# A change to a kernel

A Trainium2 kernel in raw Bass. Each change is traced through the code before it is run; then its result is given, and at the end why.

## The inputs

From the reference program:

~~~python
kernel_name = 'mk_decoder_postln_d1_seqx_r4_3c1b0a'
~~~

The reference program's inputs, by name, type and shape:

~~~text
x: float32 [16, 256, 256]
ctx_1024: float32 [16, 256, 256]
L0_attn_Wq: float32 [256, 256]
L0_attn_bq: float32 [256]
L0_attn_Wk: float32 [256, 256]
L0_attn_bk: float32 [256]
L0_attn_Wv: float32 [256, 256]
L0_attn_bv: float32 [256]
L0_attn_Wo: float32 [256, 256]
L0_attn_bo: float32 [256]
L0_xattn_in_proj_w: float32 [768, 256]
L0_xattn_in_proj_b: float32 [768]
L0_xattn_out_proj_w: float32 [256, 256]
L0_xattn_out_proj_b: float32 [256]
L0_ffn_router_weight: float32 [32, 256]
L0_ffn_router_bias: float32 [32]
L0_ffn_gate_w: float32 [32, 128, 256]
L0_ffn_up_w: float32 [32, 128, 256]
L0_ffn_down_w: float32 [32, 256, 128]
L0_ffn_shared_gate_w: float32 [256, 256]
L0_ffn_shared_up_w: float32 [256, 256]
L0_ffn_shared_down_w: float32 [256, 256]
~~~

## The kernel

This version passes the check below. Parts that the changes do not touch are left out, as marked.

~~~python
import numpy as np
import concourse.bass as bass
from concourse import mybir
from contextlib import ExitStack
P = 128
D = 256
DK = D // P
S = 256
T = S // P
H, HD = 16, 16
CH = 64
NP = H // 2
E, EI = 32, 128
GRP, GE = 4, E // 4
TOPK, TOPG = 4, 2
SH = 256
ROUTE_SCALE = 2.5
LN_EPS = 1e-5
BIG = 1e30
RW = D + 2
UNROLL = 8
ROWS = 16
YS = 4
FT = 2
STEPS = 8
WORD = 6
VW = 2 * 2 * HD
SEMAPHORES = (
    "a_gb", "a_hg", "a_k", "a_pT", "a_pr", "a_prT", "a_q", "a_sc", "a_sh", "a_tanh", "a_v",
    "a_vo", "a_x2T", "a_xbT", "a_yb", "a_z", "g_iota", "g_own", "g_row", "g_rs1", "g_rs2", "g_xc", "g_xc2", "ld_base", "ld_cT",
    "ld_const", "ld_w", "ld_we", "ld_x", "ld_xT", "p_av1", "p_av2", "p_down", "p_gu", "p_hbT", "p_k",
    "p_out2", "p_pT", "p_prT", "p_q", "p_r", "p_rank", "p_router", "p_s1", "p_s2", "p_setup", "p_shin",
    "p_shout", "p_tab", "p_v", "p_vo", "p_x1T", "p_x2T", "p_xbT", "p_z", "st_base", "st_row",
    "v_acc", "v_const", "v_hb", "v_hb1", "v_hbT", "v_hs", "v_idx", "v_key", "v_msel", "v_mx", "v_mxh", "v_nblk", "v_o",
    "v_onehot", "v_own", "v_pT", "v_pre1", "v_pre2", "v_r", "v_rd", "v_rep", "v_row", "v_setup", "v_sh",
    "v_tab", "v_th", "v_ve1", "v_ve2", "v_x1", "v_x1T", "v_x2", "v_zrow", "st_zrow",
    "a_norm", "g_frs", "g_sum", "v_fve", "v_nmr", "v_sum", *(f"{n}{u}" for n in ("ld_f", "st_out") for u in range(STEPS)),
    *(f"ld_row{u}" for u in range(ROWS)), *(f"st_y{u}" for u in range(YS)))
def shapes(nseq):
    n = nseq * S
    blocks = n * TOPK // P + E
    blocks = -(-blocks // UNROLL) * UNROLL
    return n, P + n, blocks
def constants(nseq):
    n, region, blocks = shapes(nseq)
    p = np.arange(P)
    table = blocks + UNROLL
    parts = [
        np.eye(P),
        (p[:, None] < p[None, :]),
        np.ones((P, P)),
        (p[:, None] // HD % 2 == np.arange(2)[None]),
        (p[:, None] // CH == (np.arange(VW) // (2 * HD) + np.arange(VW) // HD)[None] % 2),
        np.tile(np.arange(E) * region + P + 1.0, (P, 1)),
        (p[:, None] <= np.arange(E)[None]),
        np.tile(np.arange(table), (P, 1)),
        p[:, None],
        n * TOPK + np.arange(blocks)[None, :] * P + p[:, None],
    ]
    at, out = 0, {}
    for name, a in zip(("ident", "before", "ones", "headmask", "ownkeys", "region", "upto", "blockno", "part", "nowhere"), parts):
        out[name] = (at, a.shape[1])
        at += a.shape[1]
    return out, np.concatenate([a.astype(np.float32) for a in parts], axis=1)
def build(nc, d, out):
    F32, I32 = mybir.dt.float32, mybir.dt.int32
    ALU, ACT, AX = mybir.AluOpType, mybir.ActivationFunctionType, mybir.AxisListType
    nseq = d["x"].shape[0]
    N, REGION, BLOCKS = shapes(nseq)
    CC, _ = constants(nseq)
    TABLE = BLOCKS + UNROLL
    TILES = N // P
    routed = nc.dram_tensor("routed", (E * REGION, RW), F32).ap()
    y = nc.dram_tensor("y", (TOPK * N + BLOCKS * P, D), F32).ap()
    base = nc.dram_tensor("base", (N, D), F32).ap()
    ctx = ExitStack()
    with ctx:
        def sb(name, shape, dt=F32):
            return ctx.enter_context(nc.sbuf_tensor(f"{name}_tile", shape, dt))
        def sem(name):
            return ctx.enter_context(nc.semaphore(name))
        bank = [ctx.enter_context(nc.psum_tensor(f"bank{b}", [P, 512], F32)) for b in range(8)]
        const = sb("const", [P, sum(w for _, w in CC.values())])
        def c(name, rows=P):
            at, w = CC[name]
            return const[0:rows, at:at + w]
        ident = c("ident")
# ... lines 88 to 108 left out
        upto = sb("upto", [E, 1])
# ... lines 110 to 115 left out
        def sa(name, shape, dt=F32):
            return ctx_a.enter_context(nc.sbuf_tensor(f"{name}_tile", shape, dt))
# ... lines 118 to 132 left out
        prT = sa("prT", [P, T, T, P])
        xc = sa("xc", [P, T, D])
        st1 = sa("st1", [P, T, 6])
        ag1 = sa("ag1", [P, T, 2])
        ve1 = sa("ve1", [P, T])
        rs1 = sa("rs1", [P, T])
        x1 = sa("x1", [P, T, D])
        x1T = sa("x1T", [P, DK, S])
        half_neg = sa("half_neg", [P, T])
        qT = sa("qT", [P, DK, S])
        kM = sa("kM", [P, DK, S // CH, 2, CH])
        vM = sa("vM", [P, T, NP, VW])
        mxh = sa("mxh", [P, 4, T, 2, 2])
        sh = sa("sh", [P, 4, T, 4 * CH])
        pT = sa("pT", [P, T, NP, P])
        rden = sa("rden", [P, DK * S])
        oT = sa("oT", [P, DK, S])
        xc2 = sa("xc2", [P, T, D])
        st2 = sa("st2", [P, T, 6])
        ag2 = sa("ag2", [P, T, 2])
        ve2 = sa("ve2", [P, T])
        rs2 = sa("rs2", [P, T])
        row = sa("row", [P, TOPK, T, RW])
        x2 = sa("x2", [P, T, D])
        x2T = sa("x2T", [P, DK, S])
        hs = sa("hs", [P, DK, S])
        hsT = sa("hsT", [P, DK, S])
        acc_sb = sa("acc_sb", [P, T, D])
        sc = sa("sc", [P, T, E])
        sfc = sa("sfc", [P, T, E])
        g8 = sa("g8", [P, T, GRP, 8])
# ... lines 164 to 202 left out
        SEM = {name: sem(name) for name in SEMAPHORES}
        def after(e, semaphore, value):
            if value > 0:
                e.wait_ge(semaphore, value)
        class Own:
            def __init__(self, e, name):
                self.e, self.name, self.n = e, name, 0
            def __call__(self, ins):
                self.n += 1
                ins.then_inc(SEM[self.name], 1)
                self.e.wait_ge(SEM[self.name], self.n)
        def number(turn, u):
            return turn * UNROLL + u
        def experts(e, turn):
            out = []
            for j in range(2):
                w = e.value_load(words[0:1, bass.ds(turn, 1), j], min_val=0, max_val=E ** WORD - 1)
                out += [w // E ** v % E for v in range(WORD)]
            return out
        blk = ctx.enter_context(nc.Block())
        def turns():
            for t in range(nseq + 3):
                yield [t - part if 0 <= t - part < nseq else None for part in range(4)]
        def transpose(e, o, i):
            return e.transpose(o, i, ident)
# ... lines 228 to 266 left out
        def pe_vo(e, i):
            e.wait_ge(SEM["a_z"], i + 1)
            for t in range(T):
                for k in range(DK):
                    m = e.matmul(bank[0][:, t * D:(t + 1) * D], xT[:, k, t * P:(t + 1) * P], g_vo[:, k, :],
                                 start=k == 0, stop=k == DK - 1)
            m.then_inc(SEM["p_vo"], 1)
        def pe_scores1(e, i):
            e.wait_ge(SEM["a_z"], i + 1)
            e.wait_ge(SEM["v_r"], i + 1)
            for t in range(T):
                for k in range(DK):
                    m = e.matmul(bank[1][:, t * S:(t + 1) * S], zT[:, k, t * P:(t + 1) * P], xT[:, k, :],
                                 start=k == 0, stop=k == DK - 1)
            m.then_inc(SEM["p_s1"], 1)
        def pe_prT(e, i):
            e.wait_ge(SEM["a_pr"], i + 1)
            e.wait_ge(SEM["a_vo"], i + 1)
            for t in range(T):
                for u in range(T):
                    m = transpose(e, bank[0][:, (t * T + u) * P:(t * T + u + 1) * P], pr[:, t, u * P:(u + 1) * P])
            m.then_inc(SEM["p_prT"], 1)
        def pe_av1(e, i):
            e.wait_ge(SEM["a_prT"], i + 1)
            for t in range(T):
                for u in range(T):
                    m = e.matmul(bank[1][:, t * D:(t + 1) * D], prT[:, t, u, :], vo[:, u, :],
                                 start=u == 0, stop=u == T - 1)
            m.then_inc(SEM["p_av1"], 1)
        def pe_x1T(e, i):
            e.wait_ge(SEM["v_x1"], i + 1)
            for k in range(DK):
                for t in range(T):
                    m = transpose(e, bank[0][:, k * S + t * P:k * S + (t + 1) * P], x1[:, t, k * P:(k + 1) * P])
            m.then_inc(SEM["p_x1T"], 1)
        def pe_kv(e, i):
            e.wait_ge(SEM["ld_cT"], 16 * (i + 1))
# ... lines 304 to 310 left out
            for t in range(T):
                for h in range(2):
                    for k in range(DK):
                        m = e.matmul(bank[3 + t][:, h * P:(h + 1) * P],
                                     cT[:, k, t, h:h + 2, :].rearrange("p a c -> p (a c)"),
                                     w_cross[:, k, 2, :].rearrange("p (n h d) -> p n h d", h=2, d=HD)[:, :, h, :],
                                     start=k == 0, stop=k == DK - 1)
            m.then_inc(SEM["p_v"], 1)
        def pe_q(e, i):
            e.wait_ge(SEM["v_x1T"], i + 1)
            after(e, SEM["v_pre2"], i)
            for db in range(DK):
                for k in range(DK):
                    m = e.matmul(bank[5][:, db * S:(db + 1) * S], w_cross[:, k, 0, db * P:(db + 1) * P], x1T[:, k, :],
                                 start=k == 0, stop=k == DK - 1)
            m.then_inc(SEM["p_q"], 1)
        def pe_scores2(e, i):
            e.wait_ge(SEM["a_q"], i + 1)
            e.wait_ge(SEM["a_k"], i + 1)
            e.wait_ge(SEM["a_v"], i + 1)
            for t in range(T):
                for hf in range(DK):
# ... lines 333 to 339 left out
            m.then_inc(SEM["p_s2"], 1)
        def pe_pT(e, i):
            e.wait_ge(SEM["v_sh"], T * (i + 1))
            for t in range(T):
                e.wait_ge(SEM["a_sh"], T * i + t + 1)
                for hf in range(DK):
                    for j in range(4):
                        m = transpose(e, bank[2 + 2 * t + hf][:, j * P:(j + 1) * P], sh[:, j, t, hf * P:(hf + 1) * P])
                    m.then_inc(SEM["p_pT"], 1)
        def pe_av2(e, i):
            for t in range(T):
                e.wait_ge(SEM["a_pT"], 2 * i + t + 1)
                e.wait_ge(SEM["v_pT"], 2 * i + t + 1)
                for g in range(DK):
                    for a in range(2):
                        own = slice(a * 2 * HD, (a + 1) * 2 * HD)
                        at = slice(g * S + t * P + a * CH, g * S + t * P + (a + 1) * CH)
                        for j in range(4):
                            e.matmul(bank[2][32 * j:32 * j + 32, at], vM[:, t, 4 * g + j, own],
                                     pT[:, t, 4 * g + j, a * CH:(a + 1) * CH], start=True, stop=True)
                        for j in range(4):
                            m = e.matmul(bank[3][32 * j:32 * j + 32, at], c("ownkeys")[:, own],
                                         pT[:, t, 4 * g + j, a * CH:(a + 1) * CH], start=True, stop=True)
            m.then_inc(SEM["p_av2"], 1)
        def pe_out2(e, i):
            e.wait_ge(SEM["v_o"], i + 1)
            for t in range(T):
                for k in range(DK):
                    m = e.matmul(bank[5][:, t * D:(t + 1) * D], oT[:, k, t * P:(t + 1) * P], w_cross[:, k, 3, :],
                                 start=k == 0, stop=k == DK - 1)
            m.then_inc(SEM["p_out2"], 1)
        def pe_x2T(e, i):
            e.wait_ge(SEM["v_x2"], i + 1)
            after(e, SEM["v_key"], i)
            for k in range(DK):
                for t in range(T):
                    m = transpose(e, bank[6][:, k * S + t * P:k * S + (t + 1) * P], x2[:, t, k * P:(k + 1) * P])
            m.then_inc(SEM["p_x2T"], 1)
        def pe_router(e, i):
            e.wait_ge(SEM["a_x2T"], i + 1)
            after(e, SEM["v_acc"], i)
            e.wait_ge(SEM["ld_w"], 16 * 3)
            for t in range(T):
                for k in range(DK):
                    m = e.matmul(bank[7][:, t * E:(t + 1) * E], x2T[:, k, t * P:(t + 1) * P], w_router[:, k, :],
                                 start=k == 0, stop=k == DK - 1)
            m.then_inc(SEM["p_router"], 1)
        def pe_shared_in(e, i):
            for h in range(2):
                if h == 1:
                    e.wait_ge(SEM["a_sc"], i + 1)
                for b in range(DK):
                    for k in range(DK):
                        m = e.matmul(bank[6 + h][:, b * S:(b + 1) * S],
                                     w_shared_in[:, k, h * SH + b * P:h * SH + (b + 1) * P], x2T[:, k, :],
                                     start=k == 0, stop=k == DK - 1)
                m.then_inc(SEM["p_shin"], 1)
        def pe_shared_out(e, i):
            e.wait_ge(SEM["v_hs"], i + 1)
            for t in range(T):
                for k in range(DK):
                    m = e.matmul(bank[7][:, t * D:(t + 1) * D], hsT[:, k, t * P:(t + 1) * P], w_shared_out[:, k, :],
                                 start=k == 0, stop=k == DK - 1)
            m.then_inc(SEM["p_shout"], 1)
        def pe_rank(e, i):
            e.wait_ge(SEM["v_msel"], i + 1)
            f = lambda a: a[:, :, :].rearrange("p t x -> p (t x)")
            e.matmul(bank[6][:, 0:T * E], c("before"), f(msel), start=True, stop=False)
            m = e.matmul(bank[6][:, 0:T * E], c("ones"), f(macc), start=False, stop=True)
            m.then_inc(SEM["p_rank"], 1)
        def pe_tables(e):
            e.wait_ge(SEM["v_key"], nseq)
            e.wait_ge(SEM["v_acc"], nseq)
            e.matmul(bank[7][0:E, 0:1], macc[:, 0, :], c("ones")[:, 0:1], start=True, stop=True)\
                .then_inc(SEM["p_tab"], 1)
            e.wait_ge(SEM["v_nblk"], 1)
            e.matmul(bank[7][0:E, 1:2], c("upto", E), nblk[:, :], start=True, stop=True).then_inc(SEM["p_tab"], 1)
            e.wait_ge(SEM["v_onehot"], 1)
            e.matmul(bank[5][0:1, 0:TABLE], counts[:, :], onehot[:, :], start=True, stop=True)
            e.matmul(bank[6][0:1, 0:TABLE], c("ones", E)[:, 0:1], past[:, :], start=True, stop=True)
            e.matmul(bank[6][0:1, TABLE:2 * TABLE], nblk[:, :], past[:, :], start=True, stop=True)\
                .then_inc(SEM["p_tab"], 1)
            e.wait_ge(SEM["v_tab"], 1)
            e.matmul(bank[5][:, 0:BLOCKS], c("ones", 1), tab[:, 3, 0:BLOCKS], start=True, stop=True)\
                .then_inc(SEM["p_tab"], 1)
        def pe_xbT(e, b, u):
            n = number(b, u)
            e.wait_ge(SEM[f"ld_row{n % ROWS}"], 16 * (n // ROWS + 1))
            after(e, SEM["a_xbT"], n - 1)
            for k in range(DK):
                m = transpose(e, bank[u % 2][:, k * P:(k + 1) * P], rowsb[n % ROWS][:, k * P:(k + 1) * P])
            m.then_inc(SEM["p_xbT"], 1)
        def pe_gu(e, b, u, w):
            n = number(b, u)
            e.wait_ge(SEM["a_xbT"], n + 1)
            after(e, SEM["v_hb"], n - 1)
            for k in range(DK):
                m = e.matmul(bank[2 + u % 2][:, 0:2 * EI], xbT[u % 2][:, k * P:(k + 1) * P],
                             w_flat[:, bass.ds(w * 3 * D + k * D, D)], start=k == 0, stop=k == DK - 1)
            m.then_inc(SEM["p_gu"], 1)
        def pe_hbT(e, b, u):
            n = number(b, u)
            e.wait_ge(SEM["v_hb"], n + 1)
            transpose(e, bank[4 + u % 2][:, 0:P], hb[u % 2][:, :]).then_inc(SEM["p_hbT"], 1)
        def pe_down(e, b, u, w):
            n = number(b, u)
            e.wait_ge(SEM["v_hbT"], n + 1)
            after(e, SEM["a_yb"], n - 1)
            e.matmul(bank[6 + u % 2][:, 0:D], hbT[u % 2][:, :], w_flat[:, bass.ds(w * 3 * D + 2 * D, D)],
                     start=True, stop=True).then_inc(SEM["p_down"], 1)
        GROUPS = TILES // FT
        def flat(a):
            return a.rearrange("p t d -> p (t d)")
        def sync_out(e):
            for a in range(YS):
                e.wait_ge(SEM[f"st_y{a}"], 16 * BLOCKS // YS)
            for g in range(GROUPS):
                u = g % STEPS
                after(e, SEM[f"st_out{u}"], 16 * (g // STEPS))
                e.dma_start(f4[u][:, :, :, :],
                            y[0:TOPK * N, :].rearrange("(k p j) d -> p k j d", k=TOPK, p=P)
                            [:, :, g * FT:(g + 1) * FT, :]).then_inc(SEM[f"ld_f{u}"], 16)
# ... lines 462 to 477 left out
            def means(g):
                u, n = g % STEPS, g // STEPS + 1
                e.wait_ge(SEM["g_frs"], g + 1)
                e.scalar_tensor_tensor(fnmr[u][:, :], fag[u][:, :, 0], -1.0, frs[u][:, :], ALU.mult, ALU.mult)\
                    .then_inc(SEM["v_nmr"], 1)
# ... lines 483 to 488 left out
            def sums(g):
                u, n = g % STEPS, g // STEPS + 1
                if g == 0:
                    e.wait_ge(SEM["ld_base"], 16)
                e.wait_ge(SEM[f"ld_f{u}"], 16 * n)
                e.tensor_tensor(flat(f4[u][:, 2, :, :]), flat(f4[u][:, 2, :, :]), flat(f4[u][:, 3, :, :]), ALU.add)\
                    .then_inc(SEM["g_own"], 1)
                e.wait_ge(SEM["g_own"], g + 1)
                e.tensor_tensor(flat(f4[u][:, 2, :, :]), flat(f4[u][:, 2, :, :]),
                                flat(base_sb[:, g * FT:(g + 1) * FT, :]), ALU.add).then_inc(SEM["g_sum"], 1)
            def power(g):
                u, n = g % STEPS, g // STEPS + 1
                e.wait_ge(SEM["v_fve"], g + 1)
                e.tensor_tensor(frs[u][:, :], fve[u][:, :], fhalf[:, :], ALU.pow).then_inc(SEM["g_frs"], 1)
# ... lines 503 to 521 left out
        def _(e):
            pe_setup(e)
            for i0, i1, i2, i3 in turns():
# ... lines 525 to 537 left out
                    pe_scores2(e, i1)
                if i0 is not None:
                    pe_vo(e, i0)
                if i2 is not None:
                    pe_router(e, i2)
                if i0 is not None:
                    pe_prT(e, i0)
                if i1 is not None:
                    pe_pT(e, i1)
                if i0 is not None:
                    pe_av1(e, i0)
                if i1 is not None:
                    pe_av2(e, i1)
                if i2 is not None:
                    pe_shared_in(e, i2)
                if i0 is not None:
                    pe_x1T(e, i0)
                if i1 is not None:
                    pe_out2(e, i1)
                if i2 is not None:
                    pe_shared_out(e, i2)
            pe_tables(e)
            e.wait_ge(SEM["ld_we"], 16 * nseq)
            first = experts(e, 0)
            pe_xbT(e, 0, 0)
            pe_xbT(e, 0, 1)
            pe_gu(e, 0, 0, first[0])
            pe_xbT(e, 0, 2)
            pe_gu(e, 0, 1, first[1])
            pe_xbT(e, 0, 3)
            pe_gu(e, 0, 2, first[2])
            pe_hbT(e, 0, 0)
            for turn in range(BLOCKS // UNROLL):
                b = turn
                w = experts(e, turn)
                for u in range(UNROLL):
# ... lines 574 to 580 left out
                    pe_down(e, b, u, w[u])
        def copy(e, o, i, done):
            e.activation(o, i, ACT.Copy).then_inc(SEM[done], 1)
        def act_z(e, i):
            e.wait_ge(SEM["p_z"], i + 1)
            after(e, SEM["p_s1"], i)
            for k in range(DK):
                m = e.activation(zT[:, k, :], bank[0][:, k * S:(k + 1) * S], ACT.Identity, bias=g_bias[:, k, 0:1])
            m.then_inc(SEM["a_z"], 1)
        def act_kv(e, i):
            e.wait_ge(SEM["p_k"], i + 1)
            after(e, SEM["p_s2"], i)
            for k in range(DK):
                for hh in range(2):
                    places = slice(0, 4, 3) if hh == 0 else slice(1, 3)
                    m = e.activation(
                        kM[:, k, :, :, :].rearrange("p (t a) h c -> p t (a h) c", a=2)[:, :, places, :],
                        bank[2][:, k * S:(k + 1) * S].rearrange("p (t a c) -> p t a c", a=2, c=CH),
                        ACT.Identity, scale=c("headmask")[:, hh:hh + 1], bias=bk_masked[:, k, hh:hh + 1])
            m.then_inc(SEM["a_k"], 1)
            e.wait_ge(SEM["p_v"], i + 1)
            after(e, SEM["p_av2"], i)
            for t in range(T):
                for hh in range(2):
                    for a in range(2):
                        rows = slice((a ^ hh) * CH, ((a ^ hh) + 1) * CH)
                        at = (2 * a + hh) * HD
                        m = e.activation(vM[rows, t, :, at:at + HD],
                                         bank[3 + t][rows, hh * P:(hh + 1) * P].rearrange("p (n d) -> p n d", d=HD),
                                         ACT.Copy)
            m.then_inc(SEM["a_v"], 1)
        def act_vo(e, i):
            e.wait_ge(SEM["p_vo"], i + 1)
            after(e, SEM["p_av1"], i)
            copy(e, vo[:, :, :].rearrange("p t d -> p (t d)"), bank[0][:, :], "a_vo")
        def act_tanh(e, i):
            e.wait_ge(SEM["p_s1"], i + 1)
            after(e, SEM["v_th"], i)
            for t in range(T):
                e.activation(t1[:, t, :], bank[1][:, t * S:(t + 1) * S], ACT.Tanh, scale=0.5, bias=r_half[:, t:t + 1])
                m = e.activation(t2[:, t, :], bank[1][:, t * S:(t + 1) * S], ACT.Tanh, bias=r_sb[:, t:t + 1])
            m.then_inc(SEM["a_tanh"], 1)
        def act_pr(e, i):
            e.wait_ge(SEM["v_mx"], i + 1)
            after(e, SEM["p_prT"], i)
            for t in range(T):
                m = e.activation(pr[:, t, :], th[:, t, :], ACT.Exp, scale=0.1, bias=nmx[:, t:t + 1],
                                 accum_out=den[:, t:t + 1])
            m.then_inc(SEM["a_pr"], 1)
        def act_prT(e, i):
            e.wait_ge(SEM["p_prT"], i + 1)
            after(e, SEM["p_av1"], i)
            copy(e, prT[:, :, :, :].rearrange("p a b c -> p (a b c)"), bank[0][:, :], "a_prT")
        def act_q(e, i):
            e.wait_ge(SEM["p_q"], i + 1)
            after(e, SEM["p_s2"], i)
            for k in range(DK):
                m = e.activation(qT[:, k, :], bank[5][:, k * S:(k + 1) * S], ACT.Identity,
                                 bias=b_cross[:, k, 0:1])
            m.then_inc(SEM["a_q"], 1)
        def act_sh(e, i):
            for t in range(T):
                e.wait_ge(SEM["v_sh"], T * i + t + 1)
                e.activation(sh[:, :, t, :], sh[:, :, t, :], ACT.Exp, scale=HD ** -0.5).then_inc(SEM["a_sh"], 1)
        def act_pT(e, i):
            for t in range(T):
                e.wait_ge(SEM["p_pT"], 4 * i + 2 * t + 1)
                after(e, SEM["p_av2"], i)
                copy(e, pT[:, t, 0:4, :].rearrange("p a b -> p (a b)"), bank[2 + 2 * t][:, :], "a_pT")
        def act_x2T(e, i):
            e.wait_ge(SEM["p_x2T"], i + 1)
            after(e, SEM["p_shin"], T * i)
            copy(e, x2T[:, :, :].rearrange("p a b -> p (a b)"), bank[6][:, :], "a_x2T")
        def act_sc(e, i):
            e.wait_ge(SEM["p_router"], i + 1)
            after(e, SEM["v_msel"], i)
            e.activation(sc[:, :, :].rearrange("p a b -> p (a b)"), bank[7][:, 0:T * E], ACT.Tanh, scale=0.5)\
                .then_inc(SEM["a_sc"], 1)
        def act_gates(e, i):
            e.wait_ge(SEM["p_shin"], 2 * i + 1)
            after(e, SEM["v_hs"], i)
            e.activation(hs[:, :, :].rearrange("p a b -> p (a b)"), bank[6][:, :], ACT.Tanh, scale=0.5)\
                .then_inc(SEM["a_hg"], 1)
        def act_xbT(e, b, u):
            n = number(b, u)
            e.wait_ge(SEM["p_xbT"], n + 1)
            after(e, SEM["p_gu"], n - 1)
            copy(e, xbT[u % 2][:, :], bank[u % 2][:, 0:D], "a_xbT")
        def act_gb(e, b, u):
            n = number(b, u)
            e.wait_ge(SEM["p_gu"], n + 1)
            after(e, SEM["v_hb"], n - 1)
            e.activation(gb[u % 2][:, :], bank[2 + u % 2][:, 0:EI], ACT.Tanh, scale=0.5).then_inc(SEM["a_gb"], 1)
        def act_yb(e, b, u):
            n = number(b, u)
            e.wait_ge(SEM["p_down"], n + 1)
            after(e, SEM[f"st_y{n % YS}"], 16 * (n // YS))
            e.activation(yb[n % YS][:, :], bank[6 + u % 2][:, 0:D], ACT.Copy, scale=rowsb[n % ROWS][:, D:D + 1])\
                .then_inc(SEM["a_yb"], 1)
        @blk.scalar
        def _(e):
            e.wait_ge(SEM["v_setup"], 1)
            for i0, i1, i2, i3 in turns():
                if i1 is not None:
# ... lines 685 to 690 left out
                    act_x2T(e, i2)
                if i0 is not None:
                    act_tanh(e, i0)
                if i0 is not None:
                    act_vo(e, i0)
                if i0 is not None:
                    act_pr(e, i0)
                if i2 is not None:
                    act_sc(e, i2)
                if i1 is not None:
                    act_sh(e, i1)
                if i0 is not None:
                    act_prT(e, i0)
                if i1 is not None:
                    act_pT(e, i1)
                if i2 is not None:
                    act_gates(e, i2)
            e.wait_ge(SEM["v_tab"], 1)
            act_xbT(e, 0, 0)
            act_xbT(e, 0, 1)
            act_gb(e, 0, 0)
            act_xbT(e, 0, 2)
            act_gb(e, 0, 1)
            act_xbT(e, 0, 3)
            act_gb(e, 0, 2)
            for turn in range(BLOCKS // UNROLL):
                b = turn
                for u in range(UNROLL):
                    left = BLOCKS - number(b, u)
                    if left > 4:
                        act_xbT(e, b, u + 4)
# ... lines 722 to 725 left out
        def vec_r(e, i, ch):
            e.wait_ge(SEM["p_r"], i + 1)
            after(e, SEM["a_tanh"], i)
            ch(e.tensor_scalar(r_sb[:, :], bank[1][:, 0:T], c_bqbk[:, 0:1], None, ALU.add))
            e.tensor_scalar(r_half[:, :], r_sb[:, :], 0.5, None, ALU.mult)
            e.tensor_scalar(r_neg[:, :], r_sb[:, :], -1.0, None, ALU.mult).then_inc(SEM["v_r"], 1)
        def vec_th(e, i, ch):
            e.wait_ge(SEM["v_r"], i + 1)
            e.wait_ge(SEM["a_tanh"], i + 1)
            after(e, SEM["a_pr"], i)
            for t in range(T):
# ... lines 737 to 739 left out
            f = lambda a: a[:, :, :].rearrange("p a b -> p (a b)")
            e.scalar_tensor_tensor(f(th), f(t2), 1.5, f(th), ALU.mult, ALU.add).then_inc(SEM["v_th"], 1)
            e.wait_ge(SEM["v_th"], i + 1)
            ch(e.tensor_reduce(mx[:, :], th[:, :, :], AX.X, ALU.max))
            e.tensor_scalar(nmx[:, :], mx[:, :], -0.1, None, ALU.mult).then_inc(SEM["v_mx"], 1)
        def stats(e, ch, stats, aggr, ve, told, src):
            for t in range(T):
                m = e.bn_stats(stats[:, t, :], src[:, t, :])
            ch(m)
            for t in range(T):
                m = e.bn_aggr(aggr[:, t, :], stats[:, t, :])
            ch(m)
            e.tensor_scalar(ve[:, :], aggr[:, :, 1], LN_EPS, None, ALU.add).then_inc(SEM[told], 1)
        def normalize(e, src, aggr, rs, dst, done):
            for t in range(T):
                m = e.tensor_scalar(dst[:, t, :], src[:, t, :], aggr[:, t, 0:1], rs[:, t:t + 1],
                                    ALU.subtract, ALU.mult)
            m.then_inc(SEM[done], 1)
        def vec_x1(e, i, ch):
            e.wait_ge(SEM["p_av1"], i + 1)
            e.wait_ge(SEM["a_pr"], i + 1)
            e.wait_ge(SEM["g_xc"], i + 1)
            e.reciprocal(den[:, :], den[:, :]).then_inc(SEM["v_rd"], 1)
            e.wait_ge(SEM["v_rd"], i + 1)
            for t in range(T):
                m = e.scalar_tensor_tensor(xc[:, t, :], bank[1][:, t * D:(t + 1) * D], den[:, t:t + 1],
                                           xc[:, t, :], ALU.mult, ALU.add)
            m.then_inc(SEM["v_pre1"], 1)
            e.wait_ge(SEM["v_pre1"], i + 1)
            stats(e, ch, st1, ag1, ve1, "v_ve1", xc)
        def vec_norm1(e, i, ch):
            e.wait_ge(SEM["g_rs1"], i + 1)
            after(e, SEM["p_x1T"], i)
            after(e, SEM["g_xc2"], i)
            normalize(e, xc, ag1, rs1, x1, "v_x1")
        def vec_x1T(e, i, ch):
            e.wait_ge(SEM["p_x1T"], i + 1)
            after(e, SEM["p_q"], i)
            e.tensor_copy(x1T[:, :, :].rearrange("p a b -> p (a b)"), bank[0][:, :]).then_inc(SEM["v_x1T"], 1)
        def vec_sh(e, i, ch):
            after(e, SEM["p_pT"], 4 * i)
            e.wait_ge(SEM["p_s2"], i + 1)
            for t in range(T):
                cols = slice(t * 4 * CH, (t + 1) * 4 * CH)
                for j in range(4):
                    m = e.tensor_reduce(mxh[:, j, t, :, :].rearrange("p b c -> p (b c)"),
                                        bank[2 + j][:, cols].rearrange("p (a b) -> p a b", b=CH), AX.X, ALU.max)
                m.then_inc(SEM["v_mxh"], 1)
                e.wait_ge(SEM["v_mxh"], T * i + t + 1)
                for j in range(4):
                    most = mxh[:, j, t, :, :].rearrange("p b (c o) -> p (b c) o", o=1).to_broadcast([P, 4, CH])
                    m = e.tensor_tensor(sh[:, j, t, :].rearrange("p (b c) -> p b c", c=CH),
                                        bank[2 + j][:, cols].rearrange("p (a b) -> p a b", b=CH), most, ALU.subtract)
                m.then_inc(SEM["v_sh"], 1)
        def vec_pT(e, i, ch):
            for t in range(T):
                after(e, SEM["p_pT"], 4 * i + 2 * t + 2)
                after(e, SEM["p_av2"], i)
                e.tensor_copy(pT[:, t, 4:8, :].rearrange("p a b -> p (a b)"), bank[3 + 2 * t][:, :])\
                    .then_inc(SEM["v_pT"], 1)
        def vec_o(e, i, ch):
            e.wait_ge(SEM["p_av2"], i + 1)
            after(e, SEM["p_out2"], i)
            ch(e.reciprocal(rden[:, :], bank[3][:, :]))
            e.tensor_tensor(oT[:, :, :].rearrange("p a b -> p (a b)"), bank[2][:, :], rden[:, :], ALU.mult)\
                .then_inc(SEM["v_o"], 1)
        def vec_x2(e, i, ch):
            e.wait_ge(SEM["p_out2"], i + 1)
            e.wait_ge(SEM["g_xc2"], i + 1)
            f = lambda a: a[:, :, :].rearrange("p a b -> p (a b)")
            e.tensor_tensor(f(xc2), bank[5][:, :], f(xc2), ALU.add).then_inc(SEM["v_pre2"], 1)
            e.wait_ge(SEM["v_pre2"], i + 1)
            stats(e, ch, st2, ag2, ve2, "v_ve2", xc2)
        def vec_norm2(e, i, ch):
            e.wait_ge(SEM["g_rs2"], i + 1)
            after(e, SEM["p_x2T"], i)
            after(e, SEM["g_row"], i)
            after(e, SEM["v_acc"], i)
            normalize(e, xc2, ag2, rs2, x2, "v_x2")
        def vec_route(e, i, ch):
            e.wait_ge(SEM["a_sc"], i + 1)
            ch(e.tensor_scalar(sc[:, :, :], sc[:, :, :], 0.5, 0.5, ALU.mult, ALU.add))
            rb = bias_router[:, :].rearrange("p (a b) -> p a b", a=1).to_broadcast([P, T, E])
# ... lines 823 to 863 left out
        def vec_hs(e, i, ch):
            f = lambda a: a[:, :, :].rearrange("p a b -> p (a b)")
            e.wait_ge(SEM["a_hg"], i + 1)
            ch(e.scalar_tensor_tensor(f(hs), f(hs), 1.0, bank[6][:, :], ALU.add, ALU.mult))
            e.wait_ge(SEM["p_shin"], 2 * i + 2)
            after(e, SEM["p_shout"], i)
            e.tensor_tensor(f(hsT), f(hs), bank[7][:, :], ALU.mult).then_inc(SEM["v_hs"], 1)
        def vec_key(e, i, ch):
            e.wait_ge(SEM["p_rank"], i + 1)
# ... lines 873 to 893 left out
        def vec_acc(e, i, ch):
            e.wait_ge(SEM["p_shout"], i + 1)
            after(e, SEM["st_base"], 16 * i)
            for t in range(T):
                m = e.scalar_tensor_tensor(acc_sb[:, t, :], bank[7][:, t * D:(t + 1) * D], 0.5, x2[:, t, :],
                                           ALU.mult, ALU.add)
            m.then_inc(SEM["v_acc"], 1)
        def vec_tables(e, ch):
# ... lines 902 to 909 left out
            ch(e.tensor_scalar(past[:, :], c("blockno", E), upto[:, 0:1], None, ALU.is_ge))
            e.scalar_tensor_tensor(onehot[:, :], c("blockno", E), start[:, 0:1], past[:, :], ALU.is_ge, ALU.subtract)\
                .then_inc(SEM["v_onehot"], 1)
            e.wait_ge(SEM["p_tab"], 3)
            ch(e.tensor_tensor(tab[:, 0, :], c("blockno", 1), bank[6][0:1, TABLE:2 * TABLE], ALU.subtract))
# ... lines 915 to 930 left out
            e.nop().then_inc(SEM["v_tab"], 1)
            e.wait_ge(SEM["p_tab"], 4)
            ch(e.scalar_tensor_tensor(away[:, :], bank[5][:, 0:BLOCKS], c("part")[:, 0:1], c("nowhere"),
                                      ALU.is_gt, ALU.mult))
        def vec_hb(e, b, u):
            n = number(b, u)
            e.wait_ge(SEM["a_gb"], n + 1)
            e.scalar_tensor_tensor(hb1[u % 2][:, :], gb[u % 2][:, :], 1.0, bank[2 + u % 2][:, 0:EI],
                                   ALU.add, ALU.mult).then_inc(SEM["v_hb1"], 1)
            e.wait_ge(SEM["v_hb1"], n + 1)
            after(e, SEM["p_hbT"], n - 1)
            e.tensor_tensor(hb[u % 2][:, :], hb1[u % 2][:, :], bank[2 + u % 2][:, EI:2 * EI], ALU.mult)\
                .then_inc(SEM["v_hb"], 1)
        def vec_idx(e, n):
            e.wait_ge(SEM[f"ld_row{n % ROWS}"], 16 * (n // ROWS + 1))
            after(e, SEM[f"st_y{n % YS}"], 16 * ((n - ROWS) // YS + 1))
            e.tensor_tensor(idcol[n % ROWS][:, :], rowsb[n % ROWS][:, D + 1:RW].bitcast(I32), away[:, n:n + 1],
                            ALU.max).then_inc(SEM["v_idx"], 1)
        def vec_hbT(e, b, u):
            n = number(b, u)
            e.wait_ge(SEM["p_hbT"], n + 1)
            after(e, SEM["p_down"], n - 1)
            e.tensor_copy(hbT[u % 2][:, :], bank[4 + u % 2][:, 0:EI]).then_inc(SEM["v_hbT"], 1)
        @blk.vector
        def _(e):
# ... lines 956 to 970 left out
                    e.tensor_scalar(bk_masked[:, k, hh:hh + 1], c("headmask")[:, hh:hh + 1], b_cross[:, k, 1:2], None,
                                    ALU.mult)
            for k in range(DK):
                for j, b in enumerate((b_attn[:, k, 0:1], b_attn[:, k, 2:3], b_attn[:, k, 3:4])):
                    m = e.tensor_scalar(rep[:, k, j, :], c("ones"), b, None, ALU.mult)
            m.then_inc(SEM["v_rep"], 1)
            e.wait_ge(SEM["p_setup"], 1)
            e.tensor_copy(g_qk[:, :, :].rearrange("p a b -> p (a b)"), bank[0][:, :])
            e.tensor_copy(g_vo[:, :, :].rearrange("p a b -> p (a b)"), bank[1][:, :])
            e.tensor_copy(g_bias[:, :, :], bank[2][:, 0:4].rearrange("p (j k) -> p k j", j=2))
            e.tensor_copy(c_bqbk[:, :], bank[2][:, 8:9])
            e.tensor_copy(c_out[:, :, :].rearrange("p a b -> p (a b)"), bank[3][:, :]).then_inc(SEM["v_setup"], 1)
            for i0, i1, i2, i3 in turns():
                if i0 is not None:
                    vec_r(e, i0, ch)
                if i3 is not None:
                    vec_key(e, i3, ch)
                if i0 is not None:
                    vec_th(e, i0, ch)
                if i1 is not None:
                    vec_sh(e, i1, ch)
                if i2 is not None:
                    vec_route(e, i2, ch)
                if i1 is not None:
                    vec_pT(e, i1, ch)
                if i0 is not None:
                    vec_x1(e, i0, ch)
                if i1 is not None:
                    vec_o(e, i1, ch)
                if i0 is not None:
                    vec_norm1(e, i0, ch)
                if i2 is not None:
                    vec_hs(e, i2, ch)
                if i2 is not None:
                    vec_choice(e, i2, ch)
                if i0 is not None:
                    vec_x1T(e, i0, ch)
                if i1 is not None:
                    vec_x2(e, i1, ch)
                if i2 is not None:
                    vec_acc(e, i2, ch)
                if i1 is not None:
                    vec_norm2(e, i1, ch)
            vec_tables(e, ch)
            e.wait_ge(SEM["v_tab"], 1)
            for n in range(2):
                vec_idx(e, n)
# ... lines 1018 to 1030 left out
        def pool_xc(e, i):
            e.wait_ge(SEM["ld_x"], 16 * (i + 1))
            after(e, SEM["v_x1"], i)
            for t in range(T):
                m = e.tensor_tensor(xc[:, t, :], x_sb[:, t, :], c_out[:, 0, :], ALU.add)
            m.then_inc(SEM["g_xc"], 1)
        def pool_rs1(e, i):
            e.wait_ge(SEM["v_ve1"], i + 1)
            e.tensor_tensor(rs1[:, :], ve1[:, :], half_neg[:, :], ALU.pow).then_inc(SEM["g_rs1"], 1)
        def pool_rs2(e, i):
            e.wait_ge(SEM["v_ve2"], i + 1)
            e.tensor_tensor(rs2[:, :], ve2[:, :], half_neg[:, :], ALU.pow).then_inc(SEM["g_rs2"], 1)
        def pool_row(e, i):
            e.wait_ge(SEM["v_x2"], i + 1)
            after(e, SEM["st_row"], 16 * TOPK * T * i)
            for k in range(TOPK):
                m = e.tensor_copy(row[:, k, :, 0:D], x2[:, :, :])
            m.then_inc(SEM["g_row"], 1)
        def pool_xc2(e, i):
            e.wait_ge(SEM["v_x1"], i + 1)
            after(e, SEM["v_x2"], i)
            for t in range(T):
                m = e.tensor_tensor(xc2[:, t, :], x1[:, t, :], c_out[:, 1, :], ALU.add)
            m.then_inc(SEM["g_xc2"], 1)
        def pool_scatter(e, i):
            e.wait_ge(SEM["v_key"], i + 1)
            e.wait_ge(SEM["v_row"], i + 1)
            for t in range(T):
                for k in range(TOPK):
                    e.indirect_dma_start(routed, bass.IndirectOffsetOnAxis(ap=idx[:, t, k:k + 1], axis=0),
                                         row[:, k, t, :], None).then_inc(SEM["st_row"], 16)
        @blk.gpsimd
        def _(e):
            e.iota(dest_id[:, :, :], [[N, TOPK], [1, T]], base=-T, channel_multiplier=TILES).then_inc(SEM["g_iota"], 1)
            e.wait_ge(SEM["v_setup"], 1)
            e.wait_ge(SEM["v_const"], 1)
            for i0, i1, i2, i3 in turns():
# ... lines 1068 to 1094 left out
            def load_x(e, i):
                after(e, SEM["p_vo"], i)
                after(e, SEM["p_s1"], i)
                after(e, SEM["p_r"], i)
                e.dma_start(xT[:, :, :], d["xT"][bass.ds(i, 1), :, :].rearrange("a p (k s) -> p (a k) s", k=DK))\
                    .then_inc(SEM["ld_xT"], 16)
                after(e, SEM["g_xc"], i)
                e.dma_start(x_sb[:, :, :], d["x"][bass.ds(i, 1), :, :].rearrange("a (t p) d -> p (a t) d", p=P))\
                    .then_inc(SEM["ld_x"], 16)
            def load_c(e, i):
                after(e, SEM["p_v"], i)
                e.dma_start(cT[:, :, :, :, :].rearrange("p k t a s -> p (k t a s)"),
                            d["ctxT"][bass.ds(i, 1), :, :].rearrange("a p s -> p (a s)"))\
                    .then_inc(SEM["ld_cT"], 16)
            def store_acc(e, i):
                e.wait_ge(SEM["v_acc"], i + 1)
                e.dma_start(base.rearrange("(p j) d -> p j d", p=P)[:, i * T:(i + 1) * T, :], acc_sb[:, :, :])\
                    .then_inc(SEM["st_base"], 16)
            def load_rest(e, i):
                if i == 0:
                    e.wait_ge(SEM["v_zrow"], 1)
                    e.dma_start(routed.rearrange("(e r) w -> r e w", e=E)[0:P, :, :],
                                zrow[:, :].rearrange("p (e w) -> p e w", e=1).to_broadcast([P, E, RW]))\
                        .then_inc(SEM["st_zrow"], 16)
                share = E // nseq * 3 * D
                e.dma_start(w_flat[:, bass.ds(i * share, share)],
                            d["w_expert"].rearrange("p e n -> p (e n)")[:, bass.ds(i * share, share)])\
                    .then_inc(SEM["ld_we"], 16)
# ... lines 1123 to 1147 left out
_SHARED = ("w_attn", "b_attn", "b_cross", "bo_rows", "w_cross", "bias_router", "w_router", "w_shared_in",
           "w_shared_out", "w_expert")
def layouts(i):
# ... lines 1151 to 1157 left out
    return {
# ... lines 1159 to 1169 left out
        "bias_router": np.tile(f("L0_ffn_router_bias"), (P, 1)),
# ... lines 1171 to 1176 left out
def kernel(**inputs):
    import concourse.bacc as bacc
    from concourse.bass_utils import run_bass_kernel_spmd
    nc = bacc.Bacc("TRN2", target_bir_lowering=False, num_devices=1)
    arrays = {name: np.ascontiguousarray(a) for name, a in layouts(inputs).items()}
    d = {name: nc.dram_tensor(name, a.shape, mybir.dt.from_np(a.dtype), kind="ExternalInput").ap()
         for name, a in arrays.items()}
    shape = arrays["x"].shape
    out = nc.dram_tensor("out", (shape[0] * S, D), mybir.dt.float32, kind="ExternalOutput").ap()
    build(nc, d, out)
    r = run_bass_kernel_spmd(nc, [arrays], core_ids=[0])
    return r.results[0]["out"].reshape(shape)
~~~

## The check

Each version is built for the chip and then run in the instruction-level simulator with its race detector on. The run must end, and the outputs must be finite and agree with the reference within bounds. A version can fail by a data race, a semaphore race, a deadlock, NaN or inf, wrong values, a read of memory that it has not written, or a refusal by the build. The simulator fills memory that was never written with NaN and refuses most reads of bytes that still belong to an earlier tile.

## Change 1, to the kernel above

~~~diff
--- before.py
+++ after.py
@@ -26,13 +26,13 @@
 WORD = 6
 VW = 2 * 2 * HD
 SEMAPHORES = (
-    "a_gb", "a_hg", "a_k", "a_pT", "a_pr", "a_prT", "a_q", "a_sc", "a_sh", "a_tanh", "a_v",
+    "a_gb", "a_hg", "a_k", "a_num", "a_pT", "a_pr", "a_prT", "a_q", "a_sc", "a_sh", "a_tanh", "a_v",
     "a_vo", "a_x2T", "a_xbT", "a_yb", "a_z", "g_iota", "g_own", "g_row", "g_rs1", "g_rs2", "g_xc", "g_xc2", "ld_base", "ld_cT",
     "ld_const", "ld_w", "ld_we", "ld_x", "ld_xT", "p_av1", "p_av2", "p_down", "p_gu", "p_hbT", "p_k",
     "p_out2", "p_pT", "p_prT", "p_q", "p_r", "p_rank", "p_router", "p_s1", "p_s2", "p_setup", "p_shin",
-    "p_shout", "p_tab", "p_v", "p_vo", "p_x1T", "p_x2T", "p_xbT", "p_z", "st_base", "st_row",
+    "p_shout", "p_spread", "p_tab", "p_v", "p_vo", "p_x1T", "p_x2T", "p_xbT", "p_z", "st_base", "st_row",
     "v_acc", "v_const", "v_hb", "v_hb1", "v_hbT", "v_hs", "v_idx", "v_key", "v_msel", "v_mx", "v_mxh", "v_nblk", "v_o",
-    "v_onehot", "v_own", "v_pT", "v_pre1", "v_pre2", "v_r", "v_rd", "v_rep", "v_row", "v_setup", "v_sh",
+    "v_onehot", "v_own", "v_pT", "v_pre1", "v_pre2", "v_r", "v_rd", "v_rd2", "v_rep", "v_row", "v_setup", "v_sh",
     "v_tab", "v_th", "v_ve1", "v_ve2", "v_x1", "v_x1T", "v_x2", "v_zrow", "st_zrow",
     "a_norm", "g_frs", "g_sum", "v_fve", "v_nmr", "v_sum", *(f"{n}{u}" for n in ("ld_f", "st_out") for u in range(STEPS)),
     *(f"ld_row{u}" for u in range(ROWS)), *(f"st_y{u}" for u in range(YS)))
@@ -50,7 +50,9 @@
         (p[:, None] < p[None, :]),
         np.ones((P, P)),
         (p[:, None] // HD % 2 == np.arange(2)[None]),
-        (p[:, None] // CH == (np.arange(VW) // (2 * HD) + np.arange(VW) // HD)[None] % 2),
+        np.concatenate([((np.arange(62)[None] - 30) % 16 // 2 == 0) & (np.arange(62)[None] >= 30) &
+                        (p[:, None] // CH == (a + np.arange(62)[None]) % 2) for a in range(2)], axis=1),
+        np.concatenate([p[:, None] % 32 == 8 * g + p[None] // HD for g in range(DK)], axis=1),
         np.tile(np.arange(E) * region + P + 1.0, (P, 1)),
         (p[:, None] <= np.arange(E)[None]),
         np.tile(np.arange(table), (P, 1)),
@@ -58,7 +60,7 @@
         n * TOPK + np.arange(blocks)[None, :] * P + p[:, None],
     ]
     at, out = 0, {}
-    for name, a in zip(("ident", "before", "ones", "headmask", "ownkeys", "region", "upto", "blockno", "part", "nowhere"), parts):
+    for name, a in zip(("ident", "before", "ones", "headmask", "denmask", "spread", "region", "upto", "blockno", "part", "nowhere"), parts):
         out[name] = (at, a.shape[1])
         at += a.shape[1]
     return out, np.concatenate([a.astype(np.float32) for a in parts], axis=1)
@@ -145,7 +147,8 @@
         mxh = sa("mxh", [P, 4, T, 2, 2])
         sh = sa("sh", [P, 4, T, 4 * CH])
         pT = sa("pT", [P, T, NP, P])
-        rden = sa("rden", [P, DK * S])
+        rden = sa("rden", [P, CH])
+        num = sa("num", [P, DK * S])
         oT = sa("oT", [P, DK, S])
         xc2 = sa("xc2", [P, T, D])
         st2 = sa("st2", [P, T, 6])
@@ -352,15 +355,28 @@
                 e.wait_ge(SEM["v_pT"], 2 * i + t + 1)
                 for g in range(DK):
                     for a in range(2):
-                        own = slice(a * 2 * HD, (a + 1) * 2 * HD)
                         at = slice(g * S + t * P + a * CH, g * S + t * P + (a + 1) * CH)
                         for j in range(4):
-                            e.matmul(bank[2][32 * j:32 * j + 32, at], vM[:, t, 4 * g + j, own],
+                            e.matmul(bank[2][32 * j:32 * j + 32, at], vM[:, t, 4 * g + j, a * 2 * HD:(a + 1) * 2 * HD],
                                      pT[:, t, 4 * g + j, a * CH:(a + 1) * CH], start=True, stop=True)
-                        for j in range(4):
-                            m = e.matmul(bank[3][32 * j:32 * j + 32, at], c("ownkeys")[:, own],
-                                         pT[:, t, 4 * g + j, a * CH:(a + 1) * CH], start=True, stop=True)
+            for n in range(NP):
+                for t in range(T):
+                    for a in range(2):
+                        group = 32 * (2 * t + a)
+                        m = e.matmul(bank[3][group:group + 32, 0:CH],
+                                     c("denmask")[:, 62 * a + 30 - 2 * n:62 * a + 62 - 2 * n],
+                                     pT[:, t, n, a * CH:(a + 1) * CH], start=n == 0, stop=n == NP - 1)
             m.then_inc(SEM["p_av2"], 1)
+        def pe_spread(e, i):
+            e.wait_ge(SEM["v_rd2"], i + 1)
+            for g in range(DK):
+                for t in range(T):
+                    for a in range(2):
+                        group = slice(32 * (2 * t + a), 32 * (2 * t + a) + 32)
+                        at = slice(g * S + t * P + a * CH, g * S + t * P + (a + 1) * CH)
+                        m = e.matmul(bank[4][:, at], c("spread")[group, g * P:(g + 1) * P], rden[group, :],
+                                     start=True, stop=True)
+            m.then_inc(SEM["p_spread"], 1)
         def pe_out2(e, i):
             e.wait_ge(SEM["v_o"], i + 1)
             for t in range(T):
@@ -550,6 +566,8 @@
                     pe_av2(e, i1)
                 if i2 is not None:
                     pe_shared_in(e, i2)
+                if i1 is not None:
+                    pe_spread(e, i1)
                 if i0 is not None:
                     pe_x1T(e, i0)
                 if i1 is not None:
@@ -647,6 +665,10 @@
                 e.wait_ge(SEM["p_pT"], 4 * i + 2 * t + 1)
                 after(e, SEM["p_av2"], i)
                 copy(e, pT[:, t, 0:4, :].rearrange("p a b -> p (a b)"), bank[2 + 2 * t][:, :], "a_pT")
+        def act_num(e, i):
+            e.wait_ge(SEM["p_av2"], i + 1)
+            after(e, SEM["v_o"], i)
+            copy(e, num[:, :], bank[2][:, :], "a_num")
         def act_x2T(e, i):
             e.wait_ge(SEM["p_x2T"], i + 1)
             after(e, SEM["p_shin"], T * i)
@@ -703,6 +725,8 @@
                     act_prT(e, i0)
                 if i1 is not None:
                     act_pT(e, i1)
+                if i1 is not None:
+                    act_num(e, i1)
                 if i2 is not None:
                     act_gates(e, i2)
             e.wait_ge(SEM["v_tab"], 1)
@@ -797,11 +821,15 @@
                 after(e, SEM["p_av2"], i)
                 e.tensor_copy(pT[:, t, 4:8, :].rearrange("p a b -> p (a b)"), bank[3 + 2 * t][:, :])\
                     .then_inc(SEM["v_pT"], 1)
+        def vec_rden(e, i, ch):
+            e.wait_ge(SEM["p_av2"], i + 1)
+            after(e, SEM["p_spread"], i)
+            e.reciprocal(rden[:, :], bank[3][:, 0:CH]).then_inc(SEM["v_rd2"], 1)
         def vec_o(e, i, ch):
-            e.wait_ge(SEM["p_av2"], i + 1)
+            e.wait_ge(SEM["p_spread"], i + 1)
+            e.wait_ge(SEM["a_num"], i + 1)
             after(e, SEM["p_out2"], i)
-            ch(e.reciprocal(rden[:, :], bank[3][:, :]))
-            e.tensor_tensor(oT[:, :, :].rearrange("p a b -> p (a b)"), bank[2][:, :], rden[:, :], ALU.mult)\
+            e.tensor_tensor(oT[:, :, :].rearrange("p a b -> p (a b)"), bank[4][:, :], num[:, :], ALU.mult)\
                 .then_inc(SEM["v_o"], 1)
         def vec_x2(e, i, ch):
             e.wait_ge(SEM["p_out2"], i + 1)
@@ -996,9 +1024,11 @@
                 if i0 is not None:
                     vec_x1(e, i0, ch)
                 if i1 is not None:
+                    vec_rden(e, i1, ch)
+                if i0 is not None:
+                    vec_norm1(e, i0, ch)
+                if i1 is not None:
                     vec_o(e, i1, ch)
-                if i0 is not None:
-                    vec_norm1(e, i0, ch)
                 if i2 is not None:
                     vec_hs(e, i2, ch)
                 if i2 is not None:
~~~

### Trace

1. The hunks, in order.
- Semaphores `a_num`, `p_spread`, `v_rd2` are added.
- Constants: `ownkeys` [P,64] gives way to `denmask` [P,124] and `spread` [P,256].
- `rden` shrinks to [P,64]; `num` [P,512] is new.
- `pe_av2`: denominators now accumulate over n into `bank[3][group:group+32, 0:CH]`; the new `pe_spread` writes `bank[4][:, at]`.
- PE order: `pe_spread` follows `pe_shared_in`.
- New `act_num` copies `bank[2]` into `num`, placed after `act_pT`.
- New `vec_rden`; `vec_o` now reads `bank[4]` and `num`; Vector order becomes `vec_x1`, `vec_rden`, `vec_norm1`, `vec_o`.

2. Do the denmask values give the old sums? Old `ownkeys` column c = 32a + 16hh + d is one where p//64 == (a + 2a + hh) % 2 = (a+hh) % 2. Output row 32j + 16hh + d of block g was the denominator of head 2(4g+j) + hh.
New: the slice for (a, n) takes columns c = 30 − 2n + m, m = 0..31. For n=0, c = 30..61; for n=7, c = 16..47; all lie inside the 62. The mask is one where c ≥ 30 and (c−30) % 16 < 2, so c ∈ {30, 31, 46, 47}, that is m ∈ {2n, 2n+1, 2n+16, 2n+17}. For n=7: 14, 15, 30, 31. Parity is (a + c) % 2 = (a + m) % 2, with hh = m % 2, the same as before. Rows 0..15 of a group hold heads 0..15, and rows 16..31 repeat them, so no reciprocal of zero arises.

3. Does `spread` pick the right row? Column q of block g is one where p % 32 == 8g + q//16. With q = 32j + 16hh + d this is 8g + 2j + hh = 2n + hh, n = 4g + j. For g=1, q=127 it is row 15. One row per column, below 16. The values agree with the old layout.

4. Do four open groups in `bank[3]` disturb each other? `group` = 0, 32, 64, 96 for (t,a) = (0,0), (0,1), (1,0), (1,1). The Trainium skill, "PSUM — Partial Sum Buffer", states that a first matmul clears the written bits for the bank only on the quadrants it writes, and that groups in different quadrants are independent. Each group has one `start=n == 0`. All four contract over 128 rows, so they are column tiles, which may share a bank. All 128 partitions × 64 columns are written before `vec_rden` reads `bank[3][:, 0:CH]`.

5. Are the `pT` and `bank[3]` hazards in `pe_av2` covered? The denominator loop comes after both t trips, so after `a_pT ≥ 2i+2` and `v_pT ≥ 2i+2`. `vec_pT` at t=0 is the reader of `bank[3]`, and it is complete by then. `p_av2` sits on the last matmul, and matmuls complete in program order per the same PSUM page's section on engine instructions.

6. `rden`: written by `vec_rden` after `p_av2 ≥ i+1` and `after(e, SEM["p_spread"], i)`; read by `pe_spread` after `v_rd2 ≥ i+1`. For i=0 the `after` is skipped and no earlier reader exists; for i=1 it needs `p_spread ≥ 1`. Both directions are held. `num`: `act_num` waits `after(e, SEM["v_o"], i)`, and `vec_o` waits `a_num ≥ i+1`; likewise closed.

7. Who last read `bank[4]` before `pe_spread` writes it? `act_pT` at t=1 reads `bank[2 + 2*1]`; `pe_av2` waited `a_pT ≥ 2i+2` earlier on the PE queue. `vec_sh` read it before `pe_pT`. No reader remains.

8. Who next writes banks 2, 3 and 4? `pe_kv` of sequence i+1 writes `bank[3 + t]` and, by `act_kv`, `bank[2]`. Its waits are in lines left out. The old `vec_o` read banks 2 and 3 and signalled `v_o`. Now `pe_out2(i)` waits `v_o ≥ i+1` at the end of the same turn, ahead of anything in the next turn on the PE queue. `v_o` follows `a_num` (bank 2 read), `p_spread`, hence `v_rd2` (bank 3 read), and the bank 4 read itself. That one printed wait covers all three. The expert phase comes after the last `pe_out2` too.

9. Can the new order deadlock? PE: `pe_av2`, `pe_shared_in`, `pe_spread`, `pe_x1T`, `pe_out2`. Vector: `vec_rden` needs `p_av2`, available. `vec_norm1` needs `g_rs1`, from `vec_x1` through Pool, and `p_x1T ≥ i0` from the previous turn. `vec_o` needs `p_spread`: PE passes `pe_shared_in` once `a_sc` arrives, and `act_sc` precedes `act_num`. `act_num` needs `p_av2` and the previous `v_o`. `pe_x1T` needs `v_x1`, now issued before `vec_o`. The Pool order is left out; `pool_rs1` depends only on `v_ve1`. No cycle shows.

10. Are the `pe_spread` operands legal? `c("spread")[group, ...]` is [32,128] and `rden[group, :]` is [32,64], both SBUF fp32 and both starting at partition 0, 32, 64 or 96. The Trainium skill, "TensorE: Matmul & The Clock Gate", allows these starts and requires the row position to match the operands' start partition. It does. `vec_o` has one PSUM input, `bank[4]`, and one SBUF input, which is allowed. SBUF growth is 256 bytes for `rden` plus `num` against the old `rden`, and 1264 bytes of constants; the total cannot be formed.

11. Do the `pe_spread` matmuls conflict with one another? The loop for g=0 issues:
- (t,a)=(0,0): rows 0..31, `bank[4][:, 0:64]`
- (0,1): rows 32..63, columns 64..128
- (1,0): rows 64..95, columns 128..192
- (1,1): rows 96..127, columns 192..256

For g=1 the same row groups write columns 256..512. Each is a K=32 matmul in a different row tile from its neighbour, each writes all four quadrants of bank 4, and the only wait is `e.wait_ge(SEM["v_rd2"], i + 1)` before the loop. No semaphore lies between them. The tensor page says matmuls in distinct row groups run concurrently, starting a few ns apart. The Trainium skill, "PSUM — Partial Sum Buffer", says different row tiles may not access one bank at the same time, that software must synchronise them, and that two such writes into one bank and quadrant raised the collision error at four or more fp32 columns. Here there are 64 columns; disjoint columns do not help, and program order of completion does not prevent overlap. This is a PSUM bank conflict between TensorE writes, first met at sequence 0 between the first two matmuls of `pe_spread`.

12. Weighing. Values, waits and ordering across engines close in steps 2 to 9. Step 11 stands open, on every schedule, since the eight matmuls always issue back to back. It is expected to be reported as a bank conflict. A refusal at build, for the same pattern or for the operand start at partition 96, is the next candidate; a pass would need the detector to treat queue order as enough. The forecast is a data race on `bank[4]` in `pe_spread`.

Verdict before the run: it fails with a data race (chance of passing: 22 in 100).

### Result

The version failed with a data race.

~~~text
PsumBankConflict: PSUM bank conflict (core 0): PE WRITE(bank4) and the earlier PE WRITE(bank4) both use PSUM bank 4, partitions 0-31, and nothing orders them: the earlier instruction is PE instruction #205 and engine PE is only synchronized with PE instructions through #204. PSUM collision: two Tensor Engine matmuls from different row tiles (stationary operands at SBUF partitions 0 and 32, tiling mode 32x128) write the same PSUM bank quadrant (partitions 0-127 and 0-127) without ordering. The PE array runs different row tiles of one tiling mode concurrently; on trn2 this is NRT error 1004 (PSUM_COLLISION) at 4 or more fp32 columns per matmul and silently wrong sums at 1-2 columns.
Prior Instruction I-289 :  PE Matmult wait:S[v_rd2]>=1 out=[dt.float32@bank4_set:[[512, 128], [1, 64]]] in=[dt.float32@rden_tile_set:[[64, 32], [1, 64]], dt.float32@const_tile_set+510:[[1159, 32], [1, 128]]] start_tensor_calc=True stop_tensor_calc=True tile_size=(32, 128) tile_position=(0, 0) 
Current Instruction I-290 :  PE Matmult out=[dt.float32@bank4_set+64:[[512, 128], [1, 64]]] in=[dt.float32@rden_tile_set+2048:[[64, 32], [1, 64]], dt.float32@const_tile_set+37598:[[1159, 32], [1, 128]]] start_tensor_calc=True stop_tensor_calc=True tile_size=(32, 128) tile_position=(32, 0) 
~~~

## Trying a fix

Step 11 found it: I-289 and I-290 are the matmuls for (t,a) = (0,0) and (0,1), row tiles 0 and 32, both writing `bank[4]` with no wait between. A repair must make each row group wait for its predecessor's completion; `g` can run inside, sharing one row tile.

~~~diff
--- before.py
+++ after.py
@@ -370,12 +370,13 @@
         def pe_spread(e, i):
             e.wait_ge(SEM["v_rd2"], i + 1)
-            for g in range(DK):
-                for t in range(T):
-                    for a in range(2):
-                        group = slice(32 * (2 * t + a), 32 * (2 * t + a) + 32)
+            for t in range(T):
+                for a in range(2):
+                    after(e, SEM["p_spread"], 2 * T * i + 2 * t + a)
+                    group = slice(32 * (2 * t + a), 32 * (2 * t + a) + 32)
+                    for g in range(DK):
                         at = slice(g * S + t * P + a * CH, g * S + t * P + (a + 1) * CH)
                         m = e.matmul(bank[4][:, at], c("spread")[group, g * P:(g + 1) * P], rden[group, :],
                                      start=True, stop=True)
-            m.then_inc(SEM["p_spread"], 1)
+                    m.then_inc(SEM["p_spread"], 1)
         def pe_out2(e, i):
             e.wait_ge(SEM["v_o"], i + 1)
@@ -824,8 +825,8 @@
         def vec_rden(e, i, ch):
             e.wait_ge(SEM["p_av2"], i + 1)
-            after(e, SEM["p_spread"], i)
+            after(e, SEM["p_spread"], 2 * T * i)
             e.reciprocal(rden[:, :], bank[3][:, 0:CH]).then_inc(SEM["v_rd2"], 1)
         def vec_o(e, i, ch):
-            e.wait_ge(SEM["p_spread"], i + 1)
+            e.wait_ge(SEM["p_spread"], 2 * T * (i + 1))
             e.wait_ge(SEM["a_num"], i + 1)
             after(e, SEM["p_out2"], i)
~~~

Each row group now starts after the preceding group's last matmul has raised `p_spread`, so no two row tiles overlap in `bank[4]`. The count becomes four per sequence, and `vec_rden` and `vec_o` wait for 4i and 4(i+1). The increments a wait does not count are ordered after it. The values are unchanged. The remaining risk is a fault hidden in later instructions, such as left-out PE lines or the new order on Vector, and it looks small. Chance of passing: 88 in 100.

The patched version passed the check.

The run confirms that the patched version builds and passes; it was not run on a chip. The patch cures the fault: the waits on `p_spread` keep the row tiles apart in `bank[4]`, and give up the overlap of the four row groups. "A repair must make each row group wait" is too strong: a separate bank for each row group would also do. No other printed loop needs this mend.

## Why change 1 failed

The rule is the one that step 11 cites: different row tiles of one tiling mode run concurrently, and their writes to one bank and quadrant need an order from software, even at disjoint columns. At 64 columns a chip would be expected to raise the collision error too (not run).

The row tiles came with `pe_spread`: the denominator sums contract over all 128 partitions both before the change, in the `c("ownkeys")[:, own]` matmuls, and after it, in the `c("denmask")` matmuls.

The trace in hindsight. Step 11 decided it: it named the colliding pair, the bank and the row-tile rule. The result settles the doubts of step 12: the build accepted the operands, the start at partition 96 included, and the detector does not take queue order as enough across row tiles. Steps 8 and 9 noted left-out lines (the `pe_kv` waits, of which the one on `ld_cT` is in fact printed, and the Pool order) and rested on printed waits. The patched version keeps the engine orders and those waits, apart from the counts on `p_spread`, and ran to the end in the simulator. The trace named no second fault, and the run showed none.

To carry over. When a change adds matmuls whose operands are slices of fewer than 128 partitions, such as 32, starting at different partitions, list the PSUM bank and quadrants that each writes. Two such row tiles of one tiling mode into one bank and quadrant need a wait or an explicit drain between them, or separate banks, even at disjoint columns.
